# A change to a kernel

A Trainium2 kernel in raw Bass. Each change is traced through the code before it is run; then its result is given, and at the end why.

## The kernel

This version passes the check below. Parts that the changes do not touch are left out, as marked.

~~~python
from contextlib import ExitStack
import concourse.bass as bass
from concourse import mybir
from concourse.alu_op_type import AluOpType as ALU
F32 = mybir.dt.float32
F32R = mybir.dt.float32r
I32 = mybir.dt.int32
BF16 = mybir.dt.bfloat16
FP8 = mybir.dt.float8e4
ACT = mybir.ActivationFunctionType
AX_X = mybir.AxisListType.X
P = 128
EPS = 1e-5
EXPONENT = 0x7F800000
TINY = 2.0 ** -100
BLOCK = 32
MASKED = -(2.0 ** 126)
ACT_SHIFT = 2.0 ** 4
ACT_MAX = 7.5 * 2.0 ** -6
W_ROUND = 1.5 * 2.0 ** 22
W_MAX = 6.0
INTER_LAG = 3
RING = 4
def psum_plan(T, OC):
    plan = {s: [] for s in ("T", "O", "A", "B", "C0", "C1")}
    for a in range(2):
# ... lines 27 to 40 left out
    for oc in range(OC):
        plan["TO"[oc % 2]] += [("q", oc), ("k", oc), ("outT", oc)]
        for qt in range(T):
# ... lines 44 to 60 left out
def decoder_layer(nc, x, ctx_t, wq_t, wkv_t, wo_t, w_gate, w_up, w_down, out):
    B, N, D = x.shape
    L = ctx_t.shape[1]
    I = w_gate.shape[0]
    T = N // P
    C = D // P
    OC = C
    H = 16
    HD = D // H
    IC = I // P
    HALF = P // 2
    PAIR = 2 * HD
    SCALE = float(HD) ** -0.5
    CH = 512
    WT = w_gate.shape[0] // P
# ... lines 76 to 79 left out
    with es:
        def sb(name, shape, dt=F32):
            return es.enter_context(nc.sbuf_tensor(name, shape, dt))
        def sem(name):
            return es.enter_context(nc.semaphore(name))
# ... lines 85 to 90 left out
        ident = sb("ident", [P, P])
        ident_b = sb("ident_b", [P, P], BF16)
        causal_b = sb("causal_b", [P, P], BF16)
        parity = sb("parity", [P, H])
        minus_half = sb("minus_half", [P, 1])
        x_in = sb("x_in", [P, T, D])
        ctx_in = sb("ctx_in", [P, N])
        ctx_hl = sb("ctx_hl", [P, 2, N], F32R)
        x_res = sb("x_res", [P, T, D])
        xn = sb("xn", [P, T, D])
        out_n = xn
        stats = sb("stats", [P, 3 * T, 6])
        moments = sb("moments", [P, 3 * T, 2])
        var_eps = sb("var_eps", [P, 3 * T])
        rstd = sb("rstd", [P, 3 * T])
        blockdiag = sb("blockdiag", [P, 2, C, 4 * HALF])
        mx1 = sb("mx1", [P, 2, H])
        sum1 = sb("sum1", [P, 2, H])
        rcp1 = sb("rcp1", [P, 2, H])
        nmx2 = sb("nmx2", [P, OC * T, 4])
        sum2 = sb("sum2", [P, OC * T, 4])
        rcp2 = sb("rcp2", [P, OC * T, 4])
        recip_t = sb("recip_t", [P, 2, N])
        recip_x = sb("recip_x", [P, 2, P])
        def phase(*wanted):
            with ExitStack() as room:
                return [room.enter_context(nc.sbuf_tensor(name, shape, dt)) for name, shape, dt in wanted]
        v_own, x_t, s1, p1, pt1, tmp1, o1_t = phase(
            ("v_own", [P, T, D], F32),
            ("x_t", [P, 2, D], F32),
            ("s1", [P, 2, 1024], F32),
            ("p1", [P, 2, 1024], F32),
            ("pt1", [P, 2, 1024], F32),
            ("tmp1", [P, 2, D], F32),
            ("o1_t", [P, 2, D], F32))
        q_st, k_st, p2, q_hl, x_t2, k_hl, pt2, v_sb = phase(
            ("q_st", [3 * HD, 2, 4, N], F32R),
            ("k_st", [3 * HD, 2, 4, N], F32R),
            ("p2", [P, 4, N], F32),
            ("q_hl", [P, 2, N], F32R),
            ("x_t2", [P, 2, C, N], F32R),
            ("k_hl", [P, 2, N], F32R),
            ("pt2", [P, 4, N], F32),
            ("v_sb", [P, T, D], F32))
        inter, scaled, silu, q8, iq, iq_t, xq, xq_t, top, scale6, rscale = phase(
            ("inter", [P, RING, CH], F32),
            ("scaled", [P, RING + 1, CH], F32),
            ("silu", [P, 2, CH], F32),
            ("q8", [P, RING + 2, CH], FP8),
            ("iq", [P, RING, CH], BF16),
            ("iq_t", [P, RING, CH], BF16),
            ("xq", [P, 2, D], BF16),
            ("xq_t", [P, 2, D], BF16),
            ("top", [P, RING + 1, CH // BLOCK], F32),
            ("scale6", [P, RING + 2, CH // BLOCK], F32),
            ("rscale", [P, RING + 1, CH // BLOCK], F32))
        w_raw, w_y, w_pow, w_sum, w_clip, w_q, w_top, w_s, w_r = phase(
            ("w_raw", [P, 2, 3, D], F32), ("w_y", [P, 2, 3, D], F32), ("w_pow", [P, 3, D], F32),
            ("w_sum", [P, 3, D], F32), ("w_clip", [P, 2, 3, D], F32), ("w_q", [P, 2, 3, D], BF16),
            ("w_top", [P, 2, 3 * D // BLOCK], F32), ("w_s", [P, 2, 3 * D // BLOCK], F32),
            ("w_r", [P, 2, 3 * D // BLOCK], F32))
        wq_raw, wkv_raw = phase(("wq_raw", [P, C, D], F32), ("wkv_raw", [P, 2 * D], F32))
        psum = es.enter_context(nc.psum_tensor("psum", [P, 8, 512], F32))
        SLOT = {"T": psum[:, 0:1], "O": psum[:, 1:2], "A": psum[:, 2:4], "B": psum[:, 4:6],
                "C0": psum[:, 6:7], "C1": psum[:, 7:8]}
        filled = {s: sem(f"filled_{s}") for s in SLOT}
        freed = {s: sem(f"freed_{s}") for s in SLOT}
        def where(label):
            return SLOT[slot_of[label][0]]
        def until_free(pe, label):
            s, k = slot_of[label]
            if k:
                pe.wait_ge(freed[s], k)
        def fill_done(ins, label):
            ins.then_inc(filled[slot_of[label][0]], 1)
        def until_filled(eng, label):
            s, k = slot_of[label]
            eng.wait_ge(filled[s], k + 1)
        def until_freed(eng, label):
            s, k = slot_of[label]
            eng.wait_ge(freed[s], k + 1)
        def free(ins, label):
            ins.then_inc(freed[slot_of[label][0]], 1)
        consts_done = sem("consts_done")
        pool_chain = sem("pool_chain")
        s_load = sem("s_load")
        x_loaded, ctx_loaded = sem("x_loaded"), sem("ctx_loaded")
        signals = (
            "var_ready",
            "rstd_ready",
            "dve_chain",
            "ctx_high", "ctx_ready",
            "xn1_ready", "own_ready", "s1_ready", "p1_ready", "rcp1_ready", "x1_ready",
            "xn2_ready", "xt2_high", "xt2_ready",
            "qk_high", "stacked0", "stacked1",
            "nmx_ready", "p2_ready", "values_done", "rx_ready",
            "scale_x", "q8x_ready", "xq_ready",
            "silu_ready", "scales_ready", "scaled_ready", "q8_ready", "iq_ready",
            "out_ready", "stored")
        S = {name: sem(name) for name in signals}
        per_batch = list(S.values()) + list(filled.values()) + list(freed.values()) + [x_loaded, ctx_loaded]
        def next_round():
            nc.all_engine_barrier()
            nc.gpsimd.dma_reset()
            for s in per_batch:
                nc.gpsimd.sem_clear(s)
            nc.all_engine_barrier()
        x_dram = x.rearrange("b (t p e) d -> b e p t d", t=T, e=2)
        out_dram = out.rearrange("b (t p e) d -> b e p t d", t=T, e=2)
        wq_loaded, wkv_loaded, wo_loaded, w_high = (sem(n) for n in ("wq_loaded", "wkv_loaded", "wo_loaded", "w_high"))
        with nc.Block() as block:
            @block.sync
            def _(sp):
                sp.dma_start(wq_raw[:], wq_t.rearrange("(c p) n -> p c n", p=P)).then_inc(wq_loaded, 16)
                sp.dma_start(wkv_raw[:], wkv_t).then_inc(wkv_loaded, 16)
                sp.dma_start(wo_sb[:], wo_t.rearrange("(c p) n -> p c n", p=P)).then_inc(wo_loaded, 16)
                for e in range(2):
                    sp.dma_start(x_in[e * HALF:(e + 1) * HALF], x_dram[0, e]).then_inc(wo_loaded, 16)
                sp.dma_start(ctx_in[:], ctx_t[0]).then_inc(wo_loaded, 16)
                sp.wait_ge(wo_loaded, 64)
            @block.scalar
            def _(act):
                act.wait_ge(wq_loaded, 16)
                act.copy(wq_hl[:, 0], wq_raw[:]).then_inc(w_high, 1)
                act.wait_ge(wkv_loaded, 16)
                act.copy(wkv_hl[:, 0], wkv_raw[:]).then_inc(w_high, 1)
            @block.vector
            def _(dve):
                dve.memset(blockdiag[:], 0.0).then_inc(consts_done, 1)
                dve.wait_ge(w_high, 1)
                dve.tensor_tensor(wq_hl[:, 1], wq_raw[:], wq_hl[:, 0].bitcast(F32), ALU.subtract).then_inc(consts_done, 1)
                dve.wait_ge(w_high, 2)
                dve.tensor_tensor(wkv_hl[:, 1], wkv_raw[:], wkv_hl[:, 0].bitcast(F32),
                                  ALU.subtract).then_inc(consts_done, 1)
            @block.gpsimd
            def _(pool):
                n = [0]
                def link(ins):
                    n[0] += 1
                    ins.then_inc(pool_chain, 1)
                    pool.wait_ge(pool_chain, n[0])
                link(pool.memset(minus_half[:], -0.5))
                for one in (ident, ident_b):
                    link(pool.memset(one[:], 0.0))
                    link(pool.affine_select(out=one[:], in_=one[:], compare_op=ALU.not_equal, fill=1.0,
                                            base=0, pattern=[[-1, P]], channel_multiplier=1))
                link(pool.memset(causal_b[:], 0.0))
                for e in range(2):
                    half = causal_b[e * HALF:(e + 1) * HALF]
                    link(pool.affine_select(out=half, in_=half, compare_op=ALU.is_ge, fill=MASKED, base=e,
                                            pattern=[[-1, P]], channel_multiplier=2))
                link(pool.memset(parity[:], 0.0))
                for e in range(2):
                    link(pool.memset(parity[e * HALF:(e + 1) * HALF, e:H:2], 1.0))
        NB = 3 * D // BLOCK
# ... lines 246 to 251 left out
        def load_weights(eng, k, j):
            eng.dma_start(w_raw[:, j, 0, :], wg_dram[k, j]).then_inc(wl[j], 16)
            eng.dma_start(w_raw[:, j, 1, :], wu_dram[k, j]).then_inc(wl[j], 16)
            eng.dma_start(w_raw[:, j, 2, :].rearrange("p (r c) -> p r c", r=4), wd_dram[k, j]).then_inc(wl[j], 16)
        def flat(ap):
            return ap.rearrange("p a b -> p (a b)")
        def by_block(ap):
            return flat(ap).rearrange("p (n k) -> p n k", k=BLOCK)
        def spread(ap):
            return ap.unsqueeze(2).to_broadcast([P, NB, BLOCK])
        with nc.Fori(0, WT // 2) as k:
            with nc.Block() as block:
                @block.sync
                def _(sp):
                    for j in range(2):
                        load_weights(sp, k, j)
                @block.gpsimd
                def _(pool):
                    for j in range(2):
                        pool.wait_ge(wr_ready, j + 1)
                        pool.tensor_tensor(by_block(w_y[:, j]), by_block(w_raw[:, j]), spread(w_r[:, j]),
                                           ALU.mult).then_inc(wy_ready, 1)
                    for j in range(2):
                        pool.wait_ge(wclip_ready, j + 1)
                        pool.tensor_tensor(by_block(w_q[:, j]), by_block(w_clip[:, j]), spread(w_s[:, j]),
                                           ALU.mult).then_inc(wq_ready, 1)
                @block.vector
                def _(dve):
                    n = [0]
                    def link(ins):
                        n[0] += 1
                        ins.then_inc(w_chain, 1)
                        dve.wait_ge(w_chain, n[0])
                    def scales(j):
                        dve.wait_ge(wl[j], 48)
                        link(dve.tensor_reduce(w_top[:, j], by_block(w_raw[:, j]), AX_X, ALU.max,
                                               apply_absolute_value=True))
                        bits = w_top[:, j].bitcast(I32)
                        link(dve.tensor_scalar(bits, bits, EXPONENT, None, ALU.bitwise_and))
                        link(dve.tensor_scalar(w_s[:, j], w_top[:, j], TINY, 0.25, ALU.max, ALU.mult))
                        dve.reciprocal(w_r[:, j], w_s[:, j]).then_inc(wr_ready, 1)
                    def rounded(j):
                        y = flat(w_y[:, j])
                        dve.wait_ge(wy_ready, j + 1)
                        link(dve.tensor_scalar(flat(w_pow[:]).bitcast(I32), y.bitcast(I32), EXPONENT, None,
                                               ALU.bitwise_and))
                        link(dve.tensor_scalar(flat(w_pow[:]), flat(w_pow[:]), 1.0, W_ROUND, ALU.max, ALU.mult))
                        link(dve.tensor_tensor(flat(w_sum[:]), y, flat(w_pow[:]), ALU.add))
                        link(dve.tensor_tensor(y, flat(w_sum[:]), flat(w_pow[:]), ALU.subtract))
                        dve.tensor_scalar(flat(w_clip[:, j]), y, W_MAX, -W_MAX, ALU.min,
                                          ALU.max).then_inc(wclip_ready, 1)
                    scales(0)
                    scales(1)
                    rounded(0)
                    rounded(1)
                @block.tensor
                def _(pe):
                    for j in range(2):
                        pe.wait_ge(wq_ready, j + 1)
                        for m in range(3):
                            dst = psum[:, 3 * j + m, 0:256].bitcast(BF16)
                            for c in range(4):
                                last = pe.transpose(dst[:, c * P:(c + 1) * P], w_q[:, j, m, c * P:(c + 1) * P],
                                                    ident_b[:])
                            last.then_inc(w_turned, 1)
                @block.scalar
                def _(act):
                    for j in range(2):
                        for m, w in enumerate((wg_sb, wu_sb)):
                            act.wait_ge(w_turned, 3 * j + m + 1)
                            src = psum[:, 3 * j + m, 0:256].bitcast(BF16).rearrange("p (c o) -> p c o", c=4)
                            act.copy(w[:, :, bass.ts(k * 2 + j, P)], src).then_inc(w_stored, 1)
                        act.wait_ge(w_turned, 3 * j + 3)
                        act.copy(wd_sb[:, k * 2 + j, :], psum[:, 3 * j + 2, 0:256].bitcast(BF16)).then_inc(w_stored, 1)
            nc.all_engine_barrier()
            for s in (*wl, w_chain, wy_ready, wr_ready, wclip_ready, wq_ready, w_turned, w_stored):
# ... lines 328 to 331 left out
        def until_values(eng, u):
            oc, qt = units[u]
            if qt == T - 1:
                until_filled(eng, ("outT", oc))
            else:
                eng.wait_ge(S["values_done"], (T - 1) * oc + qt + 1)
        with nc.Fori(0, B) as b:
            with nc.Block() as block:
                @block.sync
                def _(sp):
                    sp.wait_ge(S["x1_ready"], T)
                    for e in range(2):
                        rows = slice(e * HALF, (e + 1) * HALF)
                        sp.dma_start(x_in[rows], x_dram[(b + 1) % B, e]).then_inc(x_loaded, 16)
                    sp.dma_start(ctx_in[:], ctx_t[(b + 1) % B]).then_inc(ctx_loaded, 16)
                    for t in range(T):
                        sp.wait_ge(S["out_ready"], t + 1)
                        for e in range(2):
                            rows = slice(e * HALF, (e + 1) * HALF)
                            sp.dma_start(out_dram[b, e, :, t, :], x_res[rows, t, :]).then_inc(S["stored"], 16)
                    sp.wait_ge(S["stored"], 2 * 16 * T)
                    sp.wait_ge(x_loaded, 32)
                    sp.wait_ge(ctx_loaded, 16)
                @block.gpsimd
                def _(pool):
                    def power(k):
                        pool.wait_ge(S["var_ready"], k + 1)
                        pool.tensor_tensor(rstd[:, k:k + 1], var_eps[:, k:k + 1], minus_half[:],
                                           ALU.pow).then_inc(S["rstd_ready"], 1)
                    def own_values(t):
                        pool.wait_ge(S["xn1_ready"], t + 1)
                        pool.tensor_tensor(v_own[:, t, :].rearrange("p (h d) -> p h d", h=H),
                                           xn[:, t, :].rearrange("p (h d) -> p h d", h=H),
                                           parity[:].unsqueeze(2).to_broadcast([P, H, HD]),
                                           ALU.mult).then_inc(S["own_ready"], 1)
                    def add1(t):
                        until_freed(pool, ("out1T", t))
                        pool.tensor_tensor(x_res[:, t, :], tmp1[:, t % 2, :], x_in[:, t, :],
                                           ALU.add).then_inc(S["x1_ready"], 1)
                    for t in range(T):
                        power(t)
                        own_values(t)
                    for t in range(T):
                        add1(t)
                        power(T + t)
                    for oc in range(OC):
                        if oc >= 2:
                            until_filled(pool, ("scores2", oc - 2, T - 1, 1))
                        for what in "qk":
                            until_freed(pool, (what, oc))
                        for pr in range(2):
                            for hl, st, order in ((q_hl, q_st, (0, 0, 1)), (k_hl, k_st, (0, 1, 0))):
                                for hh in (2 * pr, 2 * pr + 1):
                                    for g, part in enumerate(order):
                                        pool.dma_start(st[g * HD:(g + 1) * HD, oc % 2, hh, :],
                                                       hl[hh * HD:(hh + 1) * HD, part, :]).then_inc(
                                                           S[f"stacked{pr}"], 16)
                    for pr in range(2):
                        pool.wait_ge(S[f"stacked{pr}"], 12 * 16 * OC)
                    def by_scales(dst, src, scales, signal):
                        pool.tensor_tensor(dst.rearrange("p (n k) -> p n k", k=BLOCK),
                                           src.rearrange("p (n k) -> p n k", k=BLOCK),
                                           scales.unsqueeze(2).to_broadcast([P, CH // BLOCK, BLOCK]),
                                           ALU.mult).then_inc(S[signal], 1)
                    def scale_back_x(t):
                        pool.wait_ge(S["q8x_ready"], t + 1)
                        if t >= 2:
                            until_filled(pool, ("xqT", t - 2))
                        by_scales(xq[:, t % 2, :], q8[:, RING + t % 2, :], scale6[:, RING + t % 2, :], "xq_ready")
                    def scale_inter(i):
                        pool.wait_ge(S["scales_ready"], i + 1)
                        if i >= RING:
                            pool.wait_ge(S["q8_ready"], i - RING + 1)
                        by_scales(scaled[:, i % RING, :], inter[:, i % RING, :], rscale[:, i % RING, :],
                                  "scaled_ready")
                    def scale_back(i):
                        pool.wait_ge(S["q8_ready"], i + 1)
                        if i >= RING:
                            until_filled(pool, ("interT", i - RING))
                        by_scales(iq[:, i % RING, :], q8[:, i % RING, :], scale6[:, i % RING, :], "iq_ready")
# ... lines 412 to 423 left out
                def _(dve):
                    n = [0]
                    def link(ins):
                        n[0] += 1
                        ins.then_inc(S["dve_chain"], 1)
                        dve.wait_ge(S["dve_chain"], n[0])
                    def moments_of(src, k):
                        link(dve.bn_stats(stats[:, k, :], src))
                        link(dve.bn_aggr(moments[:, k, :], stats[:, k, :]))
                        dve.tensor_scalar(var_eps[:, k:k + 1], moments[:, k, 1:2], EPS, None,
                                          ALU.add).then_inc(S["var_ready"], 1)
                    def normalise(src, dst, k):
                        dve.wait_ge(S["rstd_ready"], k + 1)
                        return dve.tensor_scalar(dst, src, moments[:, k, 0:1], rstd[:, k:k + 1],
                                                 ALU.subtract, ALU.mult)
# ... lines 439 to 441 left out
                    dve.tensor_tensor(ctx_hl[:, 1, :], ctx_in[:], ctx_hl[:, 0, :].bitcast(F32),
                                      ALU.subtract).then_inc(S["ctx_ready"], 1)
                    for t in range(T):
                        normalise(x_in[:, t, :], xn[:, t, :], t).then_inc(S["xn1_ready"], 1)
                    def shift1(t):
                        sc = where(("scores1", t)).rearrange("p a (h k) -> p (a h) k", k=HALF)
                        until_filled(dve, ("scores1", t))
                        link(dve.tensor_reduce(mx1[:, t % 2, :], sc, AX_X, ALU.max))
                        if t >= 2:
                            dve.wait_ge(S["p1_ready"], t - 1)
                        free(dve.tensor_tensor(s1[:, t % 2, :].rearrange("p (h k) -> p h k", h=H), sc,
                                               mx1[:, t % 2, :].unsqueeze(2).to_broadcast([P, H, HALF]),
                                               ALU.subtract), ("scores1", t))
                    def sums1(t):
                        dve.wait_ge(S["p1_ready"], t + 1)
                        link(dve.tensor_reduce(sum1[:, t % 2, :], p1[:, t % 2, :].rearrange("p (h k) -> p h k", h=H),
                                               AX_X, ALU.add))
                        link(dve.reciprocal(rcp1[:, t % 2, :], sum1[:, t % 2, :]))
                        dve.tensor_tensor(rcp1[:, t % 2, :], rcp1[:, t % 2, :], parity[:],
                                          ALU.mult).then_inc(S["rcp1_ready"], 1)
                    def scale1(t):
                        label = ("out1T", t)
                        until_filled(dve, label)
                        dve.wait_ge(S["rcp1_ready"], t + 1)
                        if t >= 2:
                            dve.wait_ge(S["x1_ready"], t - 1)
                        free(dve.tensor_tensor(tmp1[:, t % 2, :].rearrange("p (h d) -> p h d", h=H),
                                          where(label)[:, 0, :].rearrange("p (h d) -> p h d", h=H),
                                          rcp1[:, t % 2, :].unsqueeze(2).to_broadcast([P, H, HD]),
                                          ALU.mult), label)
                    def low_xt2(t):
                        dve.wait_ge(S["xt2_high"], t + 1)
                        cols = slice(t * P, (t + 1) * P)
                        free(dve.tensor_tensor(x_t2[:, 1, :, cols],
                                               where(("xT2", t))[:, 0, :].rearrange("p (c k) -> p c k", c=C),
                                               x_t2[:, 0, :, cols].bitcast(F32), ALU.subtract), ("xT2", t))
                    def normalise2(t):
                        normalise(x_res[:, t, :], xn[:, t, :], T + t).then_inc(S["xn2_ready"], 1)
                    for s in range(T + 4):
# ... lines 481 to 486 left out
                        if 3 <= s <= T + 2:
                            dve.wait_ge(S["x1_ready"], s - 2)
                            moments_of(x_res[:, s - 3, :], T + s - 3)
                        if 4 <= s:
                            normalise2(s - 4)
                        if 5 <= s:
                            low_xt2(s - 5)
                    low_xt2(T - 1)
                    def low_qk(oc):
                        for j, (what, hl, scale) in enumerate((("q", q_hl, SCALE), ("k", k_hl, 1.0))):
                            dve.wait_ge(S["qk_high"], 2 * oc + j + 1)
                            free(dve.scalar_tensor_tensor(out=hl[:, 1, :], in0=where((what, oc))[:, 0, :],
                                                          scalar=scale, in1=hl[:, 0, :].bitcast(F32),
                                                          op0=ALU.mult, op1=ALU.subtract), (what, oc))
                    def maxima(u):
                        oc, qt = units[u]
                        for pr in range(2):
                            until_filled(dve, ("scores2", oc, qt, pr))
                            dve.tensor_reduce(nmx2[:, u, 2 * pr:2 * pr + 2],
                                              where(("scores2", oc, qt, pr))[:, :, 0:(qt + 1) * P], AX_X, ALU.max,
                                              negate=True).then_inc(S["nmx_ready"], 1)
                    def take_probs(u):
                        oc, qt = units[u]
# ... lines 510 to 516 left out
                    def recips(u):
# ... lines 518 to 523 left out
                        dve.tensor_copy(recip_x[:, u % 2, :].rearrange("p (h d) -> p h d", h=4),
                                        rcp2[:, u, :].unsqueeze(2).to_broadcast([P, 4, HD])).then_inc(S["rx_ready"], 1)
                    def take_out(oc):
                        until_filled(dve, ("outT", oc))
                        until_freed(dve, ("recipT", oc, T - 1))
                        free(dve.tensor_tensor(out_n[:, oc, :], where(("outT", oc))[:, 0, :],
                                               recip_t[:, oc % 2, :], ALU.mult), ("outT", oc))
# ... lines 531 to 548 left out
                    def in_blocks(ap):
                        return ap.rearrange("p (n k) -> p n k", k=BLOCK)
                    def scales_of(src, r, waits=()):
# ... lines 552 to 557 left out
                        link(dve.tensor_scalar(scale6[:, r, :], top[:, r % (RING + 1), :], TINY, ACT_SHIFT, ALU.max,
                                               ALU.mult))
                    def clip(dst, src):
                        return dve.tensor_scalar(dst, src, ACT_MAX, -ACT_MAX, ALU.min, ALU.max, saturate=False)
                    def quantise_x(t):
# ... lines 563 to 586 left out
                    def round_inter(i):
                        dve.wait_ge(S["scaled_ready"], i + 1)
                        clip(q8[:, i % RING, :], scaled[:, i % RING, :]).then_inc(S["q8_ready"], 1)
                    def take_down(t):
                        label = ("down", t)
                        until_filled(dve, label)
                        dve.tensor_tensor(x_res[:, t, :], where(label)[:, 0, :], x_res[:, t, :],
                                          ALU.add).then_inc(S["out_ready"], 1)
                    quantise_x(0)
                    quantise_x(1)
# ... lines 597 to 607 left out
                def _(act):
                    act.copy(ctx_hl[:, 0, :], ctx_in[:]).then_inc(S["ctx_high"], 1)
                    def take_x1(t):
                        label = ("xT1", t)
# ... lines 612 to 614 left out
                        turned = where(label)[:, 0, :].rearrange("p (c k) -> p c k", c=C)
                        act.copy(x_t[:, t % 2, :], where(label)[:, 0, :])
                        for hh in range(4):
                            rows = slice(hh * HD, (hh + 1) * HD)
                            e = hh % 2
                            last = act.copy(blockdiag[rows, t % 2, :, hh * HALF:(hh + 1) * HALF],
                                            turned[rows, :, e * HALF:(e + 1) * HALF])
                        free(last, label)
                    def exp1(t):
                        until_freed(act, ("scores1", t))
                        if t >= 2:
                            until_filled(act, ("probsT1", t - 2, 1))
                            act.wait_ge(S["rcp1_ready"], t - 1)
                        act.activation(p1[:, t % 2, :], s1[:, t % 2, :], ACT.Exp,
                                       scale=SCALE).then_inc(S["p1_ready"], 1)
                    def take_pt1(t):
                        for h in range(2):
                            label = ("probsT1", t, h)
                            until_filled(act, label)
                            if t >= 2:
                                until_filled(act, ("out1", t - 2))
                            free(act.copy(pt1[:, t % 2, h * 512:(h + 1) * 512], where(label)[:, 0, :]), label)
                    def take_o1(t):
                        label = ("out1", t)
                        until_filled(act, label)
                        if t >= 2:
                            until_filled(act, ("out1T", t - 2))
                        free(act.copy(o1_t[:, t % 2, :], where(label)[:, 0, :]), label)
# ... lines 643 to 654 left out
                    for t in range(T):
                        label = ("xT2", t)
                        until_filled(act, label)
                        act.copy(x_t2[:, 0, :, t * P:(t + 1) * P],
                                 where(label)[:, 0, :].rearrange("p (c k) -> p c k", c=C)).then_inc(S["xt2_high"], 1)
                    def high_qk(oc):
                        for what, hl, scale in (("q", q_hl, SCALE), ("k", k_hl, 1.0)):
                            until_filled(act, (what, oc))
                            if oc:
                                for pr in range(2):
                                    act.wait_ge(S[f"stacked{pr}"], 12 * 16 * oc)
                            act.mul(hl[:, 0, :], where((what, oc))[:, 0, :], scale).then_inc(S["qk_high"], 1)
                    def exps(u):
                        oc, qt = units[u]
                        m = (qt + 1) * P
                        for hh in range(4):
                            act.wait_ge(S["nmx_ready"], 2 * u + hh // 2 + 1)
                            if u:
                                until_filled(act, ("probsT2", *units[u - 1], hh))
                            label = ("scores2", oc, qt, hh // 2)
                            ins = act.activation(p2[:, hh, 0:m], where(label)[:, hh % 2, 0:m], ACT.Exp,
                                                 bias=nmx2[:, u, hh:hh + 1], accum_out=sum2[:, u, hh:hh + 1])
                            if hh % 2:
                                free(ins, label)
                            else:
                                ins.then_inc(S["p2_ready"], 1)
                    def take_recip(u):
                        oc, qt = units[u]
                        label = ("recipT", oc, qt)
                        until_filled(act, label)
                        if oc >= 2 and qt == 0:
                            until_freed(act, ("outT", oc - 2))
                        free(act.copy(recip_t[:, oc % 2, qt * P:(qt + 1) * P], where(label)[:, 0, 0:P]), label)
# ... lines 688 to 695 left out
                    def take_xq(t):
                        label = ("xqT", t)
                        until_filled(act, label)
                        if t >= 2:
                            until_filled(act, ("gateup", 4 * (t - 2) + 3))
                        free(act.copy(xq_t[:, t % 2], where(label)[:, 0, 0:256].bitcast(BF16)), label)
                    def silus(i):
                        label = ("gateup", i)
                        until_filled(act, label)
                        if i >= 2:
                            until_freed(act, ("gateup", i - 2))
                        act.activation(silu[:, i % 2, :], where(label)[:, 0, :], ACT.Silu).then_inc(S["silu_ready"], 1)
                    def take_inter(i):
                        label = ("interT", i)
                        until_filled(act, label)
                        free(act.copy(iq_t[:, i % RING, :], where(label)[:, 0, 0:256].bitcast(BF16)), label)
                    for i in range(len(chunks) + INTER_LAG):
                        if i < len(chunks):
                            if i % 4 == 0:
                                take_xq(i // 4)
                            silus(i)
                        if i >= INTER_LAG:
                            take_inter(i - INTER_LAG)
                @block.tensor
                def _(pe):
                    def three(dst, pairs):
                        terms = [(w[i], x[j]) for i, j in ((0, 0), (0, 1), (1, 0)) for w, x in pairs]
                        for n, (w, x) in enumerate(terms):
                            last = pe.matmul(dst, w, x, start=(n == 0), stop=(n == len(terms) - 1))
                        return last
                    def turn_x1(t):
                        label = ("xT1", t)
                        until_free(pe, label)
                        pe.wait_ge(S["xn1_ready"], t + 1)
                        for c in range(C):
                            last = pe.transpose(where(label)[:, 0, c * P:(c + 1) * P],
                                                xn[:, t, c * P:(c + 1) * P], ident[:])
                        fill_done(last, label)
                    def values_of_ctx(a):
                        for j in range(2):
                            cols = slice((2 * a + j) * P, (2 * a + j + 1) * P)
                            last = three(where(("v", a))[:, j, :],
                                         [([ctx_hl[:, i, cols] for i in range(2)],
                                           [wkv_hl[:, i, D:2 * D] for i in range(2)])])
                        fill_done(last, ("v", a))
                    def score1(t):
                        label = ("scores1", t)
                        until_free(pe, label)
                        until_freed(pe, ("xT1", t))
                        for c in range(C):
                            last = pe.matmul(where(label)[:, c // 2, (c % 2) * 256:(c % 2 + 1) * 256],
                                             x_t[:, t % 2, c * P:(c + 1) * P], blockdiag[:, t % 2, c, :],
                                             start=True, stop=True)
                        fill_done(last, label)
                    def turn_p1(t):
                        pe.wait_ge(S["p1_ready"], t + 1)
                        for h in range(2):
                            label = ("probsT1", t, h)
                            until_free(pe, label)
                            for j in range(4):
                                at = h * 512 + j * P
                                last = pe.transpose(where(label)[:, 0, j * P:(j + 1) * P],
                                                    p1[:, t % 2, at:at + P], ident[:])
                            fill_done(last, label)
                    def values1(t):
                        label = ("out1", t)
                        until_free(pe, label)
                        pe.wait_ge(S["own_ready"], t + 1)
                        for j in range(H // 2):
                            if j % 4 == 0:
                                until_freed(pe, ("probsT1", t, j // 4))
                            rows = slice(j % 2 * PAIR, (j % 2 + 1) * PAIR)
                            last = pe.matmul(where(label)[rows, 0, j // 2 * P:(j // 2 + 1) * P],
                                             v_own[:, t, j * PAIR:(j + 1) * PAIR],
                                             pt1[:, t % 2, j * P:(j + 1) * P], start=True, stop=True)
                        fill_done(last, label)
# ... lines 772 to 803 left out
                    def project(oc):
                        cols = slice(oc * P, (oc + 1) * P)
                        until_free(pe, ("q", oc))
                        fill_done(three(where(("q", oc))[:, 0, :],
                                        [([wq_hl[:, i, c, cols] for i in range(2)],
                                          [x_t2[:, i, c, :] for i in range(2)]) for c in range(C)]), ("q", oc))
                        until_free(pe, ("k", oc))
                        fill_done(three(where(("k", oc))[:, 0, :],
                                        [([wkv_hl[:, i, cols] for i in range(2)],
                                          [ctx_hl[:, i, :] for i in range(2)])]), ("k", oc))
                    def score2(u):
                        oc, qt = units[u]
                        m = (qt + 1) * P
                        for pr in range(2):
                            if qt == 0:
                                pe.wait_ge(S[f"stacked{pr}"], 12 * 16 * (oc + 1))
                            label = ("scores2", oc, qt, pr)
                            until_free(pe, label)
                            for j in range(2):
                                hh = 2 * pr + j
                                pe.matmul(where(label)[:, j, 0:m], q_st[:, oc % 2, hh, qt * P:(qt + 1) * P],
                                          k_st[:, oc % 2, hh, 0:m], start=True, stop=False)
                                last = pe.matmul(where(label)[:, j, m - P:m], ident_b[:], causal_b[:],
                                                 start=False, stop=True)
                            fill_done(last, label)
                    def turn_p2(u):
                        oc, qt = units[u]
                        for hh in range(4):
                            label = ("probsT2", oc, qt, hh)
                            until_free(pe, label)
                            if hh % 2:
                                until_freed(pe, ("scores2", oc, qt, hh // 2))
                            else:
                                pe.wait_ge(S["p2_ready"], 2 * u + hh // 2 + 1)
                            for kt in range(qt + 1):
                                last = pe.transpose(where(label)[:, 0, kt * P:(kt + 1) * P],
                                                    p2[:, hh, kt * P:(kt + 1) * P], ident[:])
                            fill_done(last, label)
                    def turn_recip(u):
                        label = ("recipT", *units[u])
                        until_free(pe, label)
                        pe.wait_ge(S["rx_ready"], u + 1)
                        fill_done(pe.transpose(where(label)[:, 0, 0:P], recip_x[:, u % 2, :], ident[:]), label)
# ... lines 847 to 941 left out
def kernel(x, ctx_512, L0_xattn_Wq, L0_xattn_Wkv_expand, L0_xattn_Wout, L0_ffn_w_gate, L0_ffn_w_up, L0_ffn_w_down):
# ... lines 943 to 959 left out
    for name, a in laid.items():
        a = _np.ascontiguousarray(a)
        arrays[f"in_{name}_dram"] = a
        args.append(nc.dram_tensor(f"in_{name}_dram", a.shape, _mybir.dt.from_np(a.dtype), kind="ExternalInput").ap())
    args.append(nc.dram_tensor("out_0_dram", x.shape, _mybir.dt.from_np(_np.dtype("float32")), kind="ExternalOutput").ap())
# ... lines 965 to 968 left out
~~~

## The check

Each version is built for the chip and then run in the instruction-level simulator with its race detector on. The run must end, and the outputs must be finite and agree with the reference within bounds. A version can fail by a data race, a semaphore race, a deadlock, NaN or inf, wrong values, a read of memory that it has not written, or a refusal by the build. The simulator fills memory that was never written with NaN and refuses most reads of bytes that still belong to an earlier tile. The race detector takes semaphore waits and drains, with what follows from them, as order. Queue order serves between TensorE's matmuls and transposes, except in the row-tile case below; on another engine it does not order a compute instruction's write after an earlier compute instruction's read, whatever the distance. It also counts as data races, when nothing orders them, two engines on one PSUM bank and 32-partition quadrant, reads included; two matmuls from different row tiles of one tiling mode into one bank and quadrant; and two Pool instructions in which different Q7 cores both read or both write the same 16 partitions, the cores being counted from each operand's start partition. A wait on an engine's compute instruction covers its earlier compute instructions. Most reads of SBUF or PSUM bytes last written under another tensor's name are refused, padding included.

## Change 1, to the kernel above

~~~diff
--- before.py
+++ after.py
@@ -104,6 +104,7 @@
         var_eps = sb("var_eps", [P, 3 * T])
         rstd = sb("rstd", [P, 3 * T])
         blockdiag = sb("blockdiag", [P, 2, C, 4 * HALF])
+        k_bd = sb("k_bd", [P, 2, 2, 4, N], F32R)
         mx1 = sb("mx1", [P, 2, H])
         sum1 = sb("sum1", [P, 2, H])
         rcp1 = sb("rcp1", [P, 2, H])
@@ -123,14 +124,12 @@
             ("pt1", [P, 2, 1024], F32),
             ("tmp1", [P, 2, D], F32),
             ("o1_t", [P, 2, D], F32))
-        q_st, k_st, p2, q_hl, x_t2, k_hl, pt2, v_sb = phase(
-            ("q_st", [3 * HD, 2, 4, N], F32R),
-            ("k_st", [3 * HD, 2, 4, N], F32R),
+        x_t2, q_hl, p2, pt2, _, v_sb = phase(
+            ("x_t2", [P, 2, C, N], F32R),
+            ("q_hl", [P, 2, 2, N], F32R),
             ("p2", [P, 4, N], F32),
-            ("q_hl", [P, 2, N], F32R),
-            ("x_t2", [P, 2, C, N], F32R),
-            ("k_hl", [P, 2, N], F32R),
             ("pt2", [P, 4, N], F32),
+            ("under_phase1", [P, N], F32),
             ("v_sb", [P, T, D], F32))
         inter, scaled, silu, q8, iq, iq_t, xq, xq_t, top, scale6, rscale = phase(
             ("inter", [P, RING, CH], F32),
@@ -182,7 +181,7 @@
             "ctx_high", "ctx_ready",
             "xn1_ready", "own_ready", "s1_ready", "p1_ready", "rcp1_ready", "x1_ready",
             "xn2_ready", "xt2_high", "xt2_ready",
-            "qk_high", "stacked0", "stacked1",
+            "qk_high",
             "nmx_ready", "p2_ready", "values_done", "rx_ready",
             "scale_x", "q8x_ready", "xq_ready",
             "silu_ready", "scales_ready", "scaled_ready", "q8_ready", "iq_ready",
@@ -191,7 +190,6 @@
         per_batch = list(S.values()) + list(filled.values()) + list(freed.values()) + [x_loaded, ctx_loaded]
         def next_round():
             nc.all_engine_barrier()
-            nc.gpsimd.dma_reset()
             for s in per_batch:
                 nc.gpsimd.sem_clear(s)
             nc.all_engine_barrier()
@@ -217,6 +215,7 @@
             @block.vector
             def _(dve):
                 dve.memset(blockdiag[:], 0.0).then_inc(consts_done, 1)
+                dve.memset(k_bd[:], 0.0).then_inc(consts_done, 1)
                 dve.wait_ge(w_high, 1)
                 dve.tensor_tensor(wq_hl[:, 1], wq_raw[:], wq_hl[:, 0].bitcast(F32), ALU.subtract).then_inc(consts_done, 1)
                 dve.wait_ge(w_high, 2)
@@ -374,20 +373,6 @@
                     for t in range(T):
                         add1(t)
                         power(T + t)
-                    for oc in range(OC):
-                        if oc >= 2:
-                            until_filled(pool, ("scores2", oc - 2, T - 1, 1))
-                        for what in "qk":
-                            until_freed(pool, (what, oc))
-                        for pr in range(2):
-                            for hl, st, order in ((q_hl, q_st, (0, 0, 1)), (k_hl, k_st, (0, 1, 0))):
-                                for hh in (2 * pr, 2 * pr + 1):
-                                    for g, part in enumerate(order):
-                                        pool.dma_start(st[g * HD:(g + 1) * HD, oc % 2, hh, :],
-                                                       hl[hh * HD:(hh + 1) * HD, part, :]).then_inc(
-                                                           S[f"stacked{pr}"], 16)
-                    for pr in range(2):
-                        pool.wait_ge(S[f"stacked{pr}"], 12 * 16 * OC)
                     def by_scales(dst, src, scales, signal):
                         pool.tensor_tensor(dst.rearrange("p (n k) -> p n k", k=BLOCK),
                                            src.rearrange("p (n k) -> p n k", k=BLOCK),
@@ -493,11 +478,18 @@
                             low_xt2(s - 5)
                     low_xt2(T - 1)
                     def low_qk(oc):
-                        for j, (what, hl, scale) in enumerate((("q", q_hl, SCALE), ("k", k_hl, 1.0))):
-                            dve.wait_ge(S["qk_high"], 2 * oc + j + 1)
-                            free(dve.scalar_tensor_tensor(out=hl[:, 1, :], in0=where((what, oc))[:, 0, :],
-                                                          scalar=scale, in1=hl[:, 0, :].bitcast(F32),
-                                                          op0=ALU.mult, op1=ALU.subtract), (what, oc))
+                        dve.wait_ge(S["qk_high"], 2 * oc + 1)
+                        label = ("q", oc)
+                        free(dve.scalar_tensor_tensor(out=q_hl[:, oc % 2, 1, :], in0=where(label)[:, 0, :],
+                                                      scalar=SCALE, in1=q_hl[:, oc % 2, 0, :].bitcast(F32),
+                                                      op0=ALU.mult, op1=ALU.subtract), label)
+                        dve.wait_ge(S["qk_high"], 2 * oc + 2)
+                        label = ("k", oc)
+                        for hh in range(4):
+                            rows = slice(hh * HD, (hh + 1) * HD)
+                            last = dve.tensor_tensor(k_bd[rows, oc % 2, 1, hh, :], where(label)[rows, 0, :],
+                                                     k_bd[rows, oc % 2, 0, hh, :].bitcast(F32), ALU.subtract)
+                        free(last, label)
                     def maxima(u):
                         oc, qt = units[u]
                         for pr in range(2):
@@ -658,12 +650,15 @@
                         act.copy(x_t2[:, 0, :, t * P:(t + 1) * P],
                                  where(label)[:, 0, :].rearrange("p (c k) -> p c k", c=C)).then_inc(S["xt2_high"], 1)
                     def high_qk(oc):
-                        for what, hl, scale in (("q", q_hl, SCALE), ("k", k_hl, 1.0)):
-                            until_filled(act, (what, oc))
-                            if oc:
-                                for pr in range(2):
-                                    act.wait_ge(S[f"stacked{pr}"], 12 * 16 * oc)
-                            act.mul(hl[:, 0, :], where((what, oc))[:, 0, :], scale).then_inc(S["qk_high"], 1)
+                        if oc >= 2:
+                            until_filled(act, ("scores2", oc - 2, T - 1, 1))
+                        until_filled(act, ("q", oc))
+                        act.mul(q_hl[:, oc % 2, 0, :], where(("q", oc))[:, 0, :], SCALE).then_inc(S["qk_high"], 1)
+                        until_filled(act, ("k", oc))
+                        for hh in range(4):
+                            rows = slice(hh * HD, (hh + 1) * HD)
+                            last = act.copy(k_bd[rows, oc % 2, 0, hh, :], where(("k", oc))[rows, 0, :])
+                        last.then_inc(S["qk_high"], 1)
                     def exps(u):
                         oc, qt = units[u]
                         m = (qt + 1) * P
@@ -718,10 +713,10 @@
                             take_inter(i - INTER_LAG)
                 @block.tensor
                 def _(pe):
-                    def three(dst, pairs):
+                    def three(dst, pairs, stop=True):
                         terms = [(w[i], x[j]) for i, j in ((0, 0), (0, 1), (1, 0)) for w, x in pairs]
                         for n, (w, x) in enumerate(terms):
-                            last = pe.matmul(dst, w, x, start=(n == 0), stop=(n == len(terms) - 1))
+                            last = pe.matmul(dst, w, x, start=(n == 0), stop=(stop and n == len(terms) - 1))
                         return last
                     def turn_x1(t):
                         label = ("xT1", t)
@@ -814,17 +809,16 @@
                     def score2(u):
                         oc, qt = units[u]
                         m = (qt + 1) * P
+                        if qt == 0:
+                            until_freed(pe, ("k", oc))
                         for pr in range(2):
-                            if qt == 0:
-                                pe.wait_ge(S[f"stacked{pr}"], 12 * 16 * (oc + 1))
                             label = ("scores2", oc, qt, pr)
                             until_free(pe, label)
                             for j in range(2):
-                                hh = 2 * pr + j
-                                pe.matmul(where(label)[:, j, 0:m], q_st[:, oc % 2, hh, qt * P:(qt + 1) * P],
-                                          k_st[:, oc % 2, hh, 0:m], start=True, stop=False)
-                                last = pe.matmul(where(label)[:, j, m - P:m], ident_b[:], causal_b[:],
-                                                 start=False, stop=True)
+                                dst = where(label)[:, j, 0:m]
+                                three(dst, [([q_hl[:, oc % 2, i, qt * P:(qt + 1) * P] for i in range(2)],
+                                             [k_bd[:, oc % 2, i, 2 * pr + j, 0:m] for i in range(2)])], stop=False)
+                                last = pe.matmul(dst[:, m - P:m], ident_b[:], causal_b[:], start=False, stop=True)
                             fill_done(last, label)
                     def turn_p2(u):
                         oc, qt = units[u]
~~~

### Trace

1. The hunks in order.
 - `k_bd` `[P, 2, 2, 4, N]` F32R is added as a persistent tensor.
 - The second `phase(...)` is reordered: `x_t2` goes first, `q_hl` grows to `[P, 2, 2, N]`, a filler `under_phase1` `[P, N]` appears, and `q_st`, `k_st` and `k_hl` go.
 - Semaphores `stacked0/1` and `dma_reset()` go.
 - DVE gains `memset(k_bd)`.
 - The Pool DMAs and their waits go.
 - `low_qk` and `high_qk` write `q_hl[:, oc % 2, ...]` and per-head rows of `k_bd`.
 - `three` gains `stop`.
 - `score2` uses `q_hl`/`k_bd` through `three`, waiting on `until_freed(pe, ("k", oc))`.

2. Sizes. `turned` splits one bank into `c=C` pieces and `rows` steps HD four times to fill P, so D = 512, C = 4, H = 16, HD = 32. `values_of_ctx(a)` takes columns `(2 * a + j) * P`; with `range(2)` for both a and j this gives T = 4, N = 512.

3. Does the new arithmetic give the scores? For head hh, `k_bd` holds K only in rows 32hh..32hh+31 of plane hh; the other rows keep the zeros of the memset. A 128-row contraction of `q_hl` with that plane is q·k of that head alone. `three` sums high·high, high·low and low·high, the three products that the stacked 96 rows gave. The first of the three has `start=True` over columns 0..m, and the causal matmul adds on the last 128 with `start=False`. The group is correct for m = 128, 256, 384 and 512.

4. Are the slices legal? Row starts are 0, 32, 64 and 96. In `low_qk` output, PSUM input and SBUF input start in the same quadrant, with only one PSUM input, which VectorE permits. The matmul has 128 rows and at most 512 columns in one bank.

5. Removed waits. Pool had waited for `scores2(oc-2, T-1, 1)`, for q and k freed, and for all `stacked`. `high_qk(oc)` now waits for `("scores2", oc - 2, T - 1, 1)` before reusing slot oc%2. At oc = 0 and 1 each slot is fresh; at oc = 2 slot 0 is reused after PE has filled the last scores of oc = 0. DVE's low parts follow through `qk_high` (1, 2; then 3, 4; finally 7, 8), one increment for q and one on the last of four K copies. PE waits for k freed, the last of the four low K subtractions on DVE; the low q write is earlier on that engine, and the ACT writes precede through `qk_high`. No stale or early operand follows from these lines. Part of the ACT and PE loop order is left out, so a cycle there cannot be excluded from print, but none is shown.

6. Does `x_t2` at the bottom of the region clash with phase 1? Each `phase` call frees its tensors on leaving the `with`, so the phases share one base. Phase 1 in KiB: `v_own` 0–8, `x_t` 8–12, `s1` 12–20, `p1` 20–28, `pt1` 28–36, `tmp1` 36–40, `o1_t` 40–44. New phase 2: `x_t2` 0–16, `q_hl` 16–24, `p2` 24–32, `pt2` 32–40, `under_phase1` 40–42, `v_sb` 42–50. ACT writes the high half of `x_t2` over `v_own`; the printed xT2 loop comes after the phase-1 helpers, and `take_o1` waits for `out1`, whose fill follows PE's reads of `v_own`. The low half covers `x_t` and part of `s1`; DVE's earlier `sums1` waits for `p1_ready`, which follows the `s1` reads. This overlay closes, subject to the left-out body of the phase-1 loop.

7. Is `v_sb` clear of phase 1? Formerly it sat at 16+16+8+4+16+4+8 = 72 KiB, beyond 44. Now `v_sb[:, 0, :]` takes 42–44, exactly `o1_t[:, 1, :]`. The filler is 512 × 4 = 2 KiB and phase 1 ends 2 KiB above it.

8. Which of the two writes is later? `values_of_ctx` fills `("v", a)` with no `until_free`, and indexes `where(("v", a))[:, j, :]` with j up to 1, so each is a two-bank label. Only A and B have two banks. Here a fill without a wait is the first in its slot, so v(0) and v(1) are k = 0 in A and B. `scores1` also indexes two banks through `c // 2`, so each has k ≥ 1 and `until_free(pe, label)` waits for a free count of at least 1: v in that slot has been evacuated before. The evacuation line is left out, but by its name and shape `v_sb` is the likely place for these values.

9. Continue to t = 1. By `score1(0)` and `score1(1)` on the two slots, v(0) and v(1) are out. Then come exp, turned probabilities, `values1(1)` and `take_o1(1)`, which runs `act.copy(o1_t[:, t % 2, :], ...)` with t % 2 = 1: bytes 42–44 KiB on all partitions now belong to `o1_t`. `take_o1(3)` writes them again. The chain through filled and freed semaphores orders the write of v before these copies, so the overlap is not primarily a race.

10. Who reads `v_sb[:, 0, :]` afterwards? `values2` is left out. `turn_p2` prepares `kt in range(qt + 1)` for every unit, so key tile 0 belongs to every unit's product with the values; nothing printed writes `v_sb` again after `take_o1`. The read meets bytes last written under `o1_t`, which is refused. It occurs in the first batch for every oc.

11. Space. `k_bd` adds 32768 bytes. The largest overlay falls from 81920 to the weights phase, 56448 (12288+12288+6144+6144+12288+6144+1152). Printed persistent tensors, without `k_bd`, come to 46756 bytes. Lines 85–90 are left out; if they hold the two F32R weight pairs, an F32 `wo_sb` and three bf16 FFN weights, they add 81920. That would be 128676 + 32768 + 56448 = 217892 against 212992 with the 16 KiB scratch that the Trainium skill subtracts, and against 229376 without it. The dtypes and the scratch setting, which may be in left-out lines of `kernel`, are not printed, so a refusal remains a real rival but is not established.

12. Other places. `dma_reset` goes along with the only printed Pool DMAs. `memset(k_bd)` precedes all uses in a separate block and is never undone, since only diagonal rows are rewritten.

13. Weighing: the overlap in steps 7 to 10 holds on every schedule if the build accepts the kernel. A space refusal would come sooner but depends on unseen lines. The forecast is a refused read of `v_sb` bytes that still hold `o1_t`.

Verdict before the run: it reads memory that it has not written, or goes out of bounds (chance of passing: 6 in 100).

### Result

The version was refused by the build.

~~~text
AssertionError: ran out of SBUF while allocating tensor w_q (dt.bfloat16[128, 2, 3, 512]); need 6144B, have 2176B (base=227168, top=229344)
  line 959, in kernel: decoder_layer(nc, *args)
  line 146, in decoder_layer: w_raw, w_y, w_pow, w_sum, w_clip, w_q, w_top, w_s, w_r = phase(
  line 118, in phase: return [room.enter_context(nc.sbuf_tensor(name, shape, dt)) for name, shape, dt in wanted]
~~~

## Trying a fix

The build asks 6144 bytes for `w_q` at base 227168 under top 229344 and has 2176. The five tensors before it, `w_raw` to `w_clip`, take 49152, so persistent tensors end at 178016. The whole weights phase of 56448 would end at 234464, 5120 too high. The line that adds persistent `k_bd`, 32768 bytes, set this off; step 11 only suspected it. A repair must also move `v_sb` off `o1_t` (steps 7 to 10), yet a wider filler makes phase 2 53248 bytes and ends at 231264. Putting `recip_t`, 4096 bytes used only after phase 1, in the filler's place cures that and lowers the base to 173920. Weights then still need 1024 bytes: the sum can be held in `w_y`, which drops `w_sum`, 6144 bytes.

~~~diff
--- before.py
+++ after.py
@@ -112,5 +112,4 @@
         sum2 = sb("sum2", [P, OC * T, 4])
         rcp2 = sb("rcp2", [P, OC * T, 4])
-        recip_t = sb("recip_t", [P, 2, N])
         recip_x = sb("recip_x", [P, 2, P])
         def phase(*wanted):
@@ -125,10 +124,10 @@
             ("tmp1", [P, 2, D], F32),
             ("o1_t", [P, 2, D], F32))
-        x_t2, q_hl, p2, pt2, _, v_sb = phase(
+        x_t2, q_hl, p2, pt2, recip_t, v_sb = phase(
             ("x_t2", [P, 2, C, N], F32R),
             ("q_hl", [P, 2, 2, N], F32R),
             ("p2", [P, 4, N], F32),
             ("pt2", [P, 4, N], F32),
-            ("under_phase1", [P, N], F32),
+            ("recip_t", [P, 2, N], F32),
             ("v_sb", [P, T, D], F32))
         inter, scaled, silu, q8, iq, iq_t, xq, xq_t, top, scale6, rscale = phase(
@@ -144,7 +143,7 @@
             ("scale6", [P, RING + 2, CH // BLOCK], F32),
             ("rscale", [P, RING + 1, CH // BLOCK], F32))
-        w_raw, w_y, w_pow, w_sum, w_clip, w_q, w_top, w_s, w_r = phase(
+        w_raw, w_y, w_pow, w_clip, w_q, w_top, w_s, w_r = phase(
             ("w_raw", [P, 2, 3, D], F32), ("w_y", [P, 2, 3, D], F32), ("w_pow", [P, 3, D], F32),
-            ("w_sum", [P, 3, D], F32), ("w_clip", [P, 2, 3, D], F32), ("w_q", [P, 2, 3, D], BF16),
+            ("w_clip", [P, 2, 3, D], F32), ("w_q", [P, 2, 3, D], BF16),
             ("w_top", [P, 2, 3 * D // BLOCK], F32), ("w_s", [P, 2, 3 * D // BLOCK], F32),
             ("w_r", [P, 2, 3 * D // BLOCK], F32))
@@ -296,6 +295,6 @@
                                                ALU.bitwise_and))
                         link(dve.tensor_scalar(flat(w_pow[:]), flat(w_pow[:]), 1.0, W_ROUND, ALU.max, ALU.mult))
-                        link(dve.tensor_tensor(flat(w_sum[:]), y, flat(w_pow[:]), ALU.add))
-                        link(dve.tensor_tensor(y, flat(w_sum[:]), flat(w_pow[:]), ALU.subtract))
+                        link(dve.tensor_tensor(y, y, flat(w_pow[:]), ALU.add))
+                        link(dve.tensor_tensor(y, y, flat(w_pow[:]), ALU.subtract))
                         dve.tensor_scalar(flat(w_clip[:, j]), y, W_MAX, -W_MAX, ALU.min,
                                           ALU.max).then_inc(wclip_ready, 1)
~~~

The weights phase ends at 173920 + 50304 = 224224 and phase 2 at 227168, both below 229344. `v_sb` starts at 44 KiB, where phase 1 ends. `recip_t` takes over the bytes of `o1_t` only after PE has filled a `recipT`, which follows its reads of `o1_t`. The in-place sum is linked and still rounds to F32. The risk left is a fault that the refusal hid, such as a cycle through the new wait in `high_qk`, whose loop is left out. Chance of passing: 72 in 100.

The patched version was refused by the build.

~~~text
AssertionError: memset: ap has dtype dt.float32r, which MEMSET cannot write (the compiler back end fails NEFF generation with NCC_IXCG864, an ISA check); memset a float32 bitcast of the access pattern instead, ap.bitcast(dt.float32), which fills it with the constant's float32 bits (a float32r matmul truncates the low 12 mantissa bits of whatever the tile holds)
  line 958, in kernel: decoder_layer(nc, *args)
  line 214, in decoder_layer: @block.vector
  line 217, in _: dve.memset(k_bd[:], 0.0).then_inc(consts_done, 1)
~~~

### A second try, on top of the first

The first fault is gone and another that it hid now shows: all phases were allocated, and the build went on to the first Vector block. There it refuses `dve.memset(k_bd[:], 0.0)`, because the access pattern has dtype float32r, which MEMSET cannot write. The line came with the change, which declares `k_bd` as F32R for the score matmuls; the printed memset before it fills `blockdiag`, which is float32. A repair has to keep the zeros outside the diagonal rows and the F32R operand of the matmul. A float32 bitcast of the pattern in the memset gives both, since the bits of 0.0 are all zero and truncation of low mantissa bits leaves them so. No other printed memset writes an F32R tensor.

~~~diff
--- before.py
+++ after.py
@@ -215,5 +215,5 @@
             def _(dve):
                 dve.memset(blockdiag[:], 0.0).then_inc(consts_done, 1)
-                dve.memset(k_bd[:], 0.0).then_inc(consts_done, 1)
+                dve.memset(k_bd[:].bitcast(F32), 0.0).then_inc(consts_done, 1)
                 dve.wait_ge(w_high, 1)
                 dve.tensor_tensor(wq_hl[:, 1], wq_raw[:], wq_hl[:, 0].bitcast(F32), ALU.subtract).then_inc(consts_done, 1)
~~~

The bitcast writes the same 32768 bytes per partition through a dtype that MEMSET accepts, and the space totals do not change. The copies and subtractions into `k_bd` write F32R as the former `k_hl` and `q_hl` lines did. What may still show at run time is a cycle through the wait of `high_qk(2)` for `scores2` of oc 0, or a race in the new overlay of phase 2. The printed waits close the overlay; the left-out loop order is the main doubt. Chance of passing: 80 in 100.

The patched version passed the check.

The patched version passes, so space and the MEMSET dtype are cured for the check; it was not run on a chip. No run tested the `v_sb` move alone. That `recip_t` overwrites `o1_t` only after PE's reads rests on the left-out loop order, as does "used only after phase 1". The patch gives up the separate `w_sum` tensor; no wait is added and the change's aim stays.

## Why change 1 failed

Every `phase` starts where the persistent tensors end, so a persistent tensor adds its size to each of them. Before the change they ended at 145248: the old second phase of 81920 then ended at the present base of `w_q`, and the weights phase at 201696, so everything fitted. The change shrank the second phase to 51200, which fits with 128 B to spare, but not the weights phase. The deciding rule is the allocator's limit; the Trainium skill's SBUF page gives 224 KiB less 16 KiB of scratch.

The second fault, shown by the first try, has a rule of its own, which that run's message gives: a memset cannot write through an F32R pattern, while a float32 bitcast of the same bytes can. The old kernel's printed memsets wrote no F32R tensor, so nothing there met the rule.

On a chip. The build refuses this version, so no program exists and nothing reaches a chip.

The trace in hindsight. Step 11 came within 220 B of the right excess and step 13 put it aside. Step 11 set 217892 against 212992, an excess of 4900; the run shows 5120. The implied phase base is 16572 above the step's 161444: likely the 16384 of scratch below the tensors, plus 188 more. The step left the scratch open.

A comparison was missed. Persistent growth plus the largest overlay is 32768 + 56448 = 89216, against 81920 before: 7296 more. The step's own figures give the old kernel 2396 B of slack under 212992; the message implies 2176. The uses of `wq_hl`, `wkv_hl`, `wo_sb`, `wg_sb`, `wu_sb` and `wd_sb` let the unprinted sizes be estimated.

The trace also passed over the refused `memset(k_bd)`: steps 1 and 12 name it, and step 1 names the dtype F32R, but no step asks whether MEMSET can write it.

Steps 7 to 10 name a likely further fault, which no run showed. The overlap of `v_sb[:, 0, :]` with `o1_t[:, 1, :]` follows from the printed shapes; the evacuation and `values2` are not printed. The patched version lacks the overlap, since `v_sb` begins at 44 KiB, where `o1_t` ends.

To carry over. When a change adds to persistent SBUF, add the growth to every overlaid phase, and compare the new persistent total plus the largest phase with the space that is left after the 16 KiB of scratch. Where some sizes are not printed, compare it with the old sum plus the old slack. Check too that each instruction on the new tensor can write its dtype.
